# A change to a kernel

A Trainium2 kernel in raw Bass. Each change is traced through the code before it is run; then its result is given, and at the end why.

## The inputs

From the reference program:

~~~python
kernel_name = 'mk_flamingo_gated_d4_seqx_r8_02ba48'
~~~

The reference program's inputs, by name, type and shape:

~~~text
x: float32 [16, 64, 256]
ctx_2048: float32 [16, 64, 256]
itok_BxS_0_1023: int32 [16, 64]
mask_BxS2_bk0: bool [16, 64]
g_xattn: float32 [4]
g_ffn: float32 [4]
L0_xattn_Wq: float32 [512, 64]
L0_xattn_Wkv: float32 [1024, 64]
L0_xattn_Wout: float32 [64, 512]
L0_xattn_bout: float32 [64]
L0_ffn_W_up: float32 [16, 448, 256]
L0_ffn_W_gate: float32 [16, 448, 256]
L0_ffn_W_down: float32 [16, 256, 448]
L0_ffn_gate_inp: float32 [16, 256]
L1_xattn_W_kvc: float32 [256, 64]
L1_xattn_W_dq: float32 [256, 96]
L1_xattn_W_uq: float32 [96, 2048]
L1_xattn_W_qr: float32 [96, 1024]
L1_xattn_W_uk: float32 [64, 2048]
L1_xattn_W_kr: float32 [64, 64]
L1_xattn_W_uv: float32 [64, 2048]
L1_xattn_W_o: float32 [2048, 256]
L1_ffn_gate_w: float32 [32, 256]
L1_ffn_gate_b: float32 [32]
L1_ffn_w_gate: float32 [32, 256, 128]
L1_ffn_b_gate: float32 [32, 128]
L1_ffn_w_up: float32 [32, 256, 128]
L1_ffn_b_up: float32 [32, 128]
L1_ffn_w_down: float32 [32, 128, 256]
L1_ffn_b_down: float32 [32, 256]
L2_ffn_classifier_w: float32 [12, 256]
L2_ffn_e_score_correction_bias: float32 [12]
L2_ffn_gate_w: float32 [8, 128, 256]
L2_ffn_up_w: float32 [8, 128, 256]
L2_ffn_down_w: float32 [8, 256, 128]
L3_xattn_ln_w: float32 [256]
L3_xattn_ln_b: float32 [256]
L3_xattn_wq: float32 [2048, 256]
L3_xattn_wq_scale: float32 []
L3_xattn_q_in_scale: float32 [256]
L3_xattn_wqx: float32 [2048, 256]
L3_xattn_wqx_scale: float32 []
L3_xattn_qx_in_scale: float32 [256]
L3_xattn_wk: float32 [1024, 256]
L3_xattn_wk_scale: float32 []
L3_xattn_k_in_scale: float32 [256]
L3_xattn_wv: float32 [1024, 256]
L3_xattn_wv_scale: float32 []
L3_xattn_v_in_scale: float32 [256]
L3_xattn_w_kv_x: float32 [2048, 256]
L3_xattn_qln_w: float32 [128]
L3_xattn_qln_b: float32 [128]
L3_xattn_kln_w: float32 [128]
L3_xattn_kln_b: float32 [128]
L3_xattn_qxln_w: float32 [128]
L3_xattn_qxln_b: float32 [128]
L3_xattn_kxln_w: float32 [128]
L3_xattn_kxln_b: float32 [128]
L3_xattn_wproj: float32 [256, 4096]
L3_xattn_proj_w_scale: float32 []
L3_xattn_proj_in_scale: float32 []
L3_xattn_proj_smooth: float32 [4096]
L3_ffn_w_gate: float32 [256, 1024]
L3_ffn_w_up: float32 [256, 1024]
L3_ffn_w_down: float32 [1024, 256]
~~~

## The kernel

This version passes the check below. Parts that the changes do not touch are left out, as marked.

~~~python
from contextlib import ExitStack
import concourse.bass as bass
from concourse import mybir
F32 = mybir.dt.float32
BF16 = mybir.dt.bfloat16
I32 = mybir.dt.int32
U32 = mybir.dt.uint32
U8 = mybir.dt.uint8
U16 = mybir.dt.uint16
ALU = mybir.AluOpType
ACT = mybir.ActivationFunctionType
X = mybir.AxisListType.X
P = 128
TOKENS, D = 1024, 256
TILES = TOKENS // P
# ... lines 16 to 24 left out
def r32(ap):
    return ap.bitcast(mybir.dt.float32r)
PRODUCTS = ((0, 0), (0, 1), (1, 0))
def tile_of(t, i):
    return t[:, bass.ts(i, 1), :].rearrange("p a n -> p (a n)")
class Steps:
    def __init__(self, eng, sem):
        self.eng, self.sem, self.n, self.turn = eng, sem, 0, 0
    def link(self, ins):
        ins.then_inc(self.sem, 1)
        self.n += 1
        self.eng.wait_ge(self.sem, self.turn + self.n)
    def loop(self, i, per_turn):
        self.turn, self.first, self.per_turn = i * per_turn, self.n, per_turn
    def end(self, turns):
        assert self.n == self.first + self.per_turn, (self.n - self.first)
        self.n, self.turn = self.first + turns * self.per_turn, 0
class Counter:
    def __init__(self, sem, base):
        self.sem, self.base = sem, base
class Kit:
# ... lines 46 to 48 left out
        self.psum = ctx.enter_context(nc.psum_tensor("psum", [P, 8, BANK], F32))
    def sb(self, name, shape, dt=F32):
        return self.ctx.enter_context(self.nc.sbuf_tensor(name, shape, dt))
    def local(self, name, shape, dt=F32):
        size = 4 if dt in (F32, I32, U32) else 2 if dt == BF16 else 1
        for n in shape[1:]:
            size *= n
        t = self.nc.alloc_sbuf_tensor_at(name, shape, dt, offset=self.base + self.top)
        self.top += (size + 31) // 32 * 32
        assert self.base + self.top <= 229000, (name, self.base + self.top)
        return t
    def sem(self, name):
        return self.ctx.enter_context(self.nc.semaphore(name))
# ... lines 62 to 64 left out
        sem, base = self.shared[name]
# ... lines 66 to 69 left out
    def banks(self, i, k):
        return self.psum[:, i:i + k, :].rearrange("p k n -> p (k n)")
def norm_stage(k, feature_major, parts=None):
# ... lines 73 to 78 left out
    x, xn, xnT, psum = k.x, k.xn, k.xnT, k.psum
    def vector(v, st):
# ... lines 81 to 88 left out
        for t in range(TILES):
            v.tensor_scalar(xn[:, t, :], x[:, t, :], k.mean_var[:, t, 0:1], k.rstd[:, t:t + 1],
                            ALU.subtract, ALU.mult).then_inc(rows_ready.sem, 1)
        v.wait_ge(rows_ready.sem, rows_ready.base + TILES)
        if parts:
            both, high, low = parts
            for m in range(TILES // 2):
                c = slice(m * PAIR, (m + 1) * PAIR)
                v.wait_ge(high.sem, high.base + m + 1)
                v.tensor_tensor(r32(both[:, 1, :, c]), psum[:, m, :].rearrange("p (h n) -> p h n", h=2), both[:, 0, :, c],
                                ALU.subtract).then_inc(low.sem, 1)
# ... lines 100 to 104 left out
    def scalar(a):
        if parts:
            both, high, low = parts
            for m in range(TILES // 2):
                a.wait_ge(turned.sem, turned.base + 2 * m + 2)
                a.copy(r32(both[:, 0, :, m * PAIR:(m + 1) * PAIR]), psum[:, m, :].rearrange("p (h n) -> p h n", h=2)
                       ).then_inc(high.sem, 1)
        elif feature_major:
            for t in range(TILES):
                a.wait_ge(turned.sem, turned.base + t + 1)
                a.copy(xnT[:, :, t * P:(t + 1) * P], psum[:, t % 2, 0:2 * P].rearrange("p (h n) -> p h n", h=2)
                       ).then_inc(copied.sem, 1)
            a.wait_ge(copied.sem, copied.base + TILES)
    def tensor(pe):
        pe.wait_ge(rows_ready.sem, rows_ready.base + (1 if feature_major else TILES))
        if parts:
            for t in range(TILES):
                pe.wait_ge(rows_ready.sem, rows_ready.base + t + 1)
                for h in range(2):
                    at = h * PAIR + (t % 2) * P
                    ins = pe.transpose(psum[:, t // 2, at:at + P], xn[:, t, h * P:(h + 1) * P], k.ident[:, :])
                ins.then_inc(turned.sem, 1)
        elif feature_major:
            for t in range(TILES):
                pe.wait_ge(rows_ready.sem, rows_ready.base + t + 1)
                if t >= 2:
                    pe.wait_ge(copied.sem, copied.base + t - 1)
                for h in range(2):
                    ins = pe.transpose(psum[:, t % 2, h * P:(h + 1) * P], xn[:, t, h * P:(h + 1) * P], k.ident[:, :])
                ins.then_inc(turned.sem, 1)
            pe.wait_ge(copied.sem, copied.base + TILES)
    return dict(vector=vector, gpsimd=gpsimd, scalar=scalar, tensor=tensor)
def l0_attention(k):
    nc, psum, ins, gate = k.nc, k.psum, k.ins, k.gate
    HEADS, HD = 8, 64
    UNITS = 4 * HEADS
    TURNS, DEPTH = TILES // 2, 8
    k.top = 0
    wq = k.local("l0_wq", [HD, HEADS, P])
    wk = k.local("l0_wk", [HD, HEADS, HD])
    wv = k.local("l0_wv", [HD, HEADS, HD])
    wo = k.local("l0_wo", [HD, HEADS, HD])
    bout = k.local("l0_bout", [P, 1])
# ... lines 148 to 154 stand in the diff
    nmax = k.local("l0_nmax", [P, 2, 2])
    rsum = k.local("l0_rsum", [P, 2, 4])
    scaled = k.local("l0_scaled", [P, 2, HEADS, HD])
    out_t = k.local("l0_out_t", [P, 2, 2, P])
# ... lines 159 to 165 stand in the diff
    pv_done, half_read = k.sem("l0_pv_done"), k.sem("l0_half_read")
    out_ready, out_turned, x_added = k.sem("l0_out_ready"), k.sem("l0_out_turned"), k.sem("l0_x_added")
    def head(i, g, lag=0):
        return not isinstance(i, int) or 0 <= UNITS * i + g - lag < TURNS * UNITS
    def later(i, g, n):
        return not isinstance(i, int) or UNITS * i + g >= n
    def next_batch(i, g):
        n = g // HEADS + 1
        return n if not isinstance(i, int) or 4 * i + n < 4 * TURNS else None
    def all_stages(eng, stage, loop=lambda i: None, end=lambda: None):
        for g in range(DEPTH):
            stage(0, g)
        with eng.Fori(0, TURNS - 1) as i:
            loop(i)
            for g in range(DEPTH, DEPTH + UNITS):
                stage(i, g)
            end()
        for g in range(DEPTH, DEPTH + UNITS):
            stage(TURNS - 1, g)
    def sync(sp):
        for dst, name in ((wq, "l0_wq"), (wk, "l0_wk"), (wv, "l0_wv"), (wo, "l0_wo"), (bout, "l0_bout")):
            sp.dma_start(dst[:], ins[name]).then_inc(w_in, 16)
        def load_ctx(t, s):
            for b in range(2):
                src = ins["ctx"][bass.ts(t * 2 + b, 1)].rearrange("a s d -> (a s) d")
                for half in range(2):
                    sp.dma_start(ctx2[64 * half:64 * half + 64, s, b, :], src).then_inc(ctx_in[s], 16)
        for s in range(2):
            load_ctx(s, s)
        with sp.Fori(0, TILES // 2 - 1) as i:
            for s in range(2):
                sp.wait_ge(x_added, 2 * i + s + 2)
                load_ctx(2 * i + 2 + s, s)
# ... lines 199 to 204 stand in the diff
            c = slice(h * HD, (h + 1) * HD)
            pe.matmul(psum[:, 2, c], wq[:, h, :], wk[:, h, :], start=True, stop=True)
            last = pe.matmul(psum[0:HD, 3, c], wv[:, h, :], wo[:, h, :], start=True, stop=True)
        last.then_inc(folded, 1)
        pe.wait_ge(fold_copied, 3)
        def t_of(i, n):
            s, b = n // 2 % 2, n % 2
            if later(i, n * HEADS, 1):
                pe.wait_ge(u_copied, 4 * i + n)
            if b == 0 and later(i, n * HEADS, 1):
                pe.wait_ge(x_added, 2 * i + n // 2)
            for hp in range(4):
                last = pe.matmul(psum[:, 6 + hp // 2, 256 * (hp % 2):256 * (hp % 2) + 256],
                                 a_pad[:, b, hp * P:(hp + 1) * P], tile_of(k.xn, 2 * i + n // 2),
                                 start=True, stop=True)
            last.then_inc(t_done, 1)
        def u_of(i, n):
            s, b = n // 2 % 2, n % 2
            pe.wait_ge(ctx_in[s], 64 * (i + n // 4 + 1))
            pe.wait_ge(t_copied, 4 * i + n + 1)
            for jt in range(2):
                last = pe.matmul(psum[:, 6 + jt, :], ctx2[0:HD, s, b, jt * P:(jt + 1) * P], b_t[:, :],
                                 start=True, stop=True)
            last.then_inc(u_done, 1)
        def sim(i, g):
            n, h = divmod(g, HEADS)
# ... lines 231 to 243 stand in the diff
            if later(i, g, 2):
                pe.wait_ge(turn_copied, UNITS * i + g - 1)
            for jt in range(2):
                for it in range(2):
                    last = pe.transpose(psum[:, 2 + g % 2, 256 * jt + it * P:256 * jt + (it + 1) * P],
                                        probs[:, g % 2, it, jt * P:(jt + 1) * P], k.ident[:, :])
            last.then_inc(turned, 1)
        def pv(i, g):
            n, h = divmod(g, HEADS)
            pe.wait_ge(turn_copied, UNITS * i + g + 1)
            if h == 0:
                pe.wait_ge(u_copied, 4 * i + n + 1)
            if h % 4 == 0 and later(i, g, 1):
                pe.wait_ge(half_read, 8 * i + g // 4)
            for it in range(2):
                for jt in range(2):
                    last = pe.matmul(psum[:, 4 + it, 65 * (h % 4):65 * (h % 4) + 65],
                                     probs_t[:, g % 2, jt, it * P:(it + 1) * P], u_sb[:, n % 2, jt, h, :],
                                     start=(jt == 0), stop=(jt == 1))
            last.then_inc(pv_done, 1)
        def turn_out(i, s, made):
            pe.wait_ge(out_ready, 2 * i + s + 1)
            pe.wait_ge(u_copied, made)
            for it in range(2):
                last = pe.transpose(psum[:, 6, it * P:(it + 1) * P], out_t[:, s, it, :], k.ident[:, :])
            last.then_inc(out_turned, 1)
        def stage(i, g):
            if head(i, g):
                sim(i, g)
            if head(i, g, 1):
                turn(i, g - 1)
            if head(i, g, 2):
                pv(i, g - 2)
            n = next_batch(i, g)
            if g % HEADS == 2 and n is not None:
                t_of(i, n)
            if g % HEADS == 4 and n is not None:
                u_of(i, n)
            if g in (22, 38):
                turn_out(i, g // 38, 4 * i + (g // HEADS + 2 if n is not None else 4))
        t_of(0, 0)
        u_of(0, 0)
        all_stages(pe, stage)
    def vector(v, st):
        v.sem_inc(x_added, 1)
        def normalise(i, half):
            n, hf = divmod(half, 2)
            v.wait_ge(pv_done, UNITS * i + 4 * half + 4)
            pair = psum[:, 4:6, 0:260].rearrange("p k (h o) -> p k h o", h=4)
            st.link(v.reciprocal(rsum[:, :, :], pair[:, :, :, HD]))
            for it in range(2):
                last = v.tensor_tensor(scaled[:, it, 4 * hf:4 * hf + 4, :], pair[:, it, :, 0:HD],
                                       repeat(rsum[:, it, :], 2, HD), ALU.mult)
            last.then_inc(half_read, 1)
            if hf == 1:
                v.wait_ge(half_read, 8 * i + half + 1)
                s, b = n // 2 % 2, n % 2
                for it in range(2):
                    last = v.tensor_reduce(out_t[:, s, it, b * HD:(b + 1) * HD],
                                           scaled[:, it, :, :].rearrange("p h o -> p o h"), X, ALU.add)
                if b == 1:
                    last.then_inc(out_ready, 1)
        def add(i, s):
            v.wait_ge(out_turned, 2 * i + s + 1)
            st.link(v.tensor_scalar(upd[:, :], psum[:, 6, 0:256], bout[:, 0:1], gate, ALU.add, ALU.mult))
# ... lines 309 to 314 stand in the diff
                if later(i, g, 2):
                    v.wait_ge(probs_ready, UNITS * i + g - 1)
                v.tensor_reduce(nmax[:, g % 2, :], psum[:, g % 2, :].rearrange("p (t j) -> p t j", t=2), X,
                                ALU.max, negate=True).then_inc(nmax_ready, 1)
            if head(i, g, 1):
                v.wait_ge(turned, UNITS * i + g)
                if later(i, g, 3):
                    v.wait_ge(pv_done, UNITS * i + g - 2)
                v.tensor_copy(probs_t[:, (g - 1) % 2, :, :].rearrange("p a n -> p (a n)"),
# ... lines 324 to 331 stand in the diff
        a.wait_ge(folded, 1)
        a.copy(a_pad[0:64, 0, :], psum[0:64, 2, :]).then_inc(fold_copied, 1)
        a.copy(a_pad[64:128, 1, :], psum[64:128, 2, :]).then_inc(fold_copied, 1)
        a.copy(b_t[:, :], psum[0:64, 3, :]).then_inc(fold_copied, 1)
# ... lines 336 to 342 stand in the diff
                last = a.copy(u_sb[:, n % 2, jt, :, 0:HD], psum[:, 6 + jt, :].rearrange("p (h o) -> p h o", h=HEADS))
            last.then_inc(u_copied, 1)
        def stage(i, g):
            if head(i, g):
                a.wait_ge(nmax_ready, UNITS * i + g + 1)
                if later(i, g, 2):
                    a.wait_ge(turned, UNITS * i + g - 1)
                for it in range(2):
                    last = a.activation(probs[:, g % 2, it, :], psum[:, g % 2, 256 * it:256 * it + 256], ACT.Exp,
                                        bias=nmax[:, g % 2, it:it + 1])
                last.then_inc(probs_ready, 1)
            n = next_batch(i, g)
            if g % HEADS == 2 and n is not None:
                t_copy(i, n)
            if g % HEADS == 4 and n is not None:
                u_copy(i, n)
        t_copy(0, 0)
        u_copy(0, 0)
        all_stages(a, stage)
    return dict(sync=sync, gpsimd=gpsimd, tensor=tensor, vector=vector, scalar=scalar)
def top_mask(v, st, k, scores, E, top, buf):
    for t in range(TILES):
        ins = v.max(buf["top8"][:, t, :], scores[:, t, :])
    st.link(ins)
    for t in range(TILES):
        ins = v.max_index(buf["place"][:, t, :], buf["top8"][:, t, :], scores[:, t, :])
    st.link(ins)
    st.link(v.tensor_copy(buf["place_f"][:, :, :], buf["place"][:, :, :]))
    mask, hit = buf["mask"], buf["hit"]
    for j in range(top):
        st.link(v.tensor_tensor(mask[:, :, :] if j == 0 else hit[:, :, :], repeat(k.iota[:, 0:E], 1, TILES),
                                repeat(buf["place_f"][:, :, j], 2, E), ALU.is_equal))
        if j:
            st.link(v.tensor_tensor(mask[:, :, :], mask[:, :, :], hit[:, :, :], ALU.add))
def routed_ffn(k, name, E, H, HT, top, kind):
    nc, psum, ins, gate = k.nc, k.psum, k.ins, k.gate
    LOGITS = {"l0": E, "l1": E, "l2": 12}[kind]
# ... lines 380 to 441 left out
    def sync(sp):
# ... lines 443 to 454 left out
        with sp.Fori(0, E // 2 - 1) as i:
# ... lines 456 to 462 left out
    def tensor(pe):
        pe.wait_ge(small_in.sem, small_in.base + 16 * n_small)
        pe.wait_ge(gate_low.sem, gate_low.base + 1)
        for n in range(2):
            pe.wait_ge(xn_low.sem, xn_low.base + 2 * n + 2)
            for m, (xp, wp, h) in enumerate((a, b, h) for h in range(2) for a, b in PRODUCTS):
                last = pe.matmul(psum[:, 4 + n, :], r32(gate_w2[:, wp, h, :]), r32(xnT2[:, xp, h, n * 512:n * 512 + 512]),
# ... lines 470 to 476 left out
        def gate_up(e, s):
            pe.wait_ge(gu_low.sem, gu_low.base + e + 1)
            for u in range(NU):
# ... lines 480 to 482 left out
                for g in range(2):
                    for m, (wp, xp, h) in enumerate((a, b, h) for h in range(2) for a, b in PRODUCTS):
                        last = pe.matmul(psum[0:H, 2 * (u % 2) + g, :], r32(w_gu2[:, s, wp, h, g, ht * H:(ht + 1) * H]),
                                         r32(xnT2[:, xp, h, nh * 512:nh * 512 + 512]), start=(m == 0), stop=(m == 5))
                last.then_inc(gu_ready.sem, 1)
        def down(e, s):
            pe.wait_ge(w_dn_low.sem, w_dn_low.base + e + 1)
            pe.wait_ge(hid_low.sem, hid_low.base + NU * e + NU)
            for pair in range(4):
# ... lines 492 to 495 left out
                for half in range(2):
                    t = 2 * pair + half
                    for m, (hp, wp, ht) in enumerate((a, b, ht) for ht in range(HT) for a, b in PRODUCTS):
                        last = pe.matmul(psum[:, 4 + pair, D * half:D * half + D],
                                         r32(hid2[:, s, hp, ht, t * P:(t + 1) * P]), r32(w_dn2[:, s, wp, ht, :]),
# ... lines 501 to 513 left out
        with pe.Fori(0, E // 2 - 1) as i:
# ... lines 515 to 521 left out
    def vector(v, st):
        v.sem_inc(dn_ready.sem, 4)
        def token_weights():
# ... lines 525 to 531 left out
            if kind == "l2":
                st.link(v.tensor_reduce(total[:, :], logits[:, :, :], X, ALU.max))
                v.tensor_tensor(shifted[:, :, :], logits[:, :, :], repeat(total[:, :], 2, LOGITS), ALU.subtract
# ... lines 535 to 548 left out
            else:
                top_mask(v, st, k, logits, LOGITS, top, buf)
                v.tensor_tensor(shifted[:, :, :], logits[:, :, :], repeat(buf["top8"][:, :, 0], 2, LOGITS), ALU.subtract
# ... lines 552 to 602 left out
        if kind == "l1":
            v.wait_ge(w_turn_ready.sem, w_turn_ready.base + 2)
            flat = k.x[:, :, :].rearrange("p t d -> p (t d)")
            st.link(v.tensor_tensor(flat, flat, k.banks(4, 4), ALU.add))
# ... lines 607 to 609 left out
        with v.Fori(0, E // 2 - 1) as i:
# ... lines 611 to 621 left out
    def run(eng, prepare_gate_up, prepare_down, unit, add, after_first=lambda: None):
        def expert(e, s, turn):
            for u in range(NU):
                if u == (NU // 2 if HT > 1 else 0) and not (isinstance(e, int) and e == E - 1):
                    prepare_gate_up(e + 1, 1 - s, turn + s)
                if u == 0:
                    prepare_down(e, s, turn)
# ... lines 629 to 631 left out
        with eng.Fori(0, E // 2 - 1) as i:
# ... lines 633 to 639 left out
    def scalar(a):
        def prepare_gate_up(e, s, turn):
            a.wait_ge(w_in[s].sem, w_in[s].base + 16 * (turn + 1))
            if not (isinstance(e, int) and e < 2):
                a.wait_ge(gu_ready.sem, gu_ready.base + NU * (e - 1))
            a.copy(r32(w_gu2[:, s, 0]), w_gu[:, s]).then_inc(gu_high.sem, 1)
        def prepare_down(e, s, turn):
            a.wait_ge(w_dn_in[s].sem, w_dn_in[s].base + 16 * (turn + 1))
            if not (isinstance(e, int) and e == 0):
                a.wait_ge(dn_ready.sem, dn_ready.base + 4 * e)
            a.copy(r32(w_dn2[:, s, 0]), w_dn[:, s]).then_inc(w_dn_high.sem, 1)
        def unit(e, s, u):
# ... lines 652 to 661 left out
            a.copy(r32(hid2[:, s, 0, ht, nh * 512:nh * 512 + 512]), hid[:, u % 2, :]).then_inc(hid_high.sem, 1)
        def add(e, s):
            a.copy(w_cur_a[:, s, :], w_all[:, bass.ts(e, 1), :].rearrange("p a t -> p (a t)")).then_inc(w_cur_a_ready.sem, 1)
# ... lines 665 to 674 left out
        a.copy(r32(gate_w2[:, 0]), gate_w[:, :, :]).then_inc(gate_high.sem, 1)
        prepare_gate_up(0, 0, 0)
        for n in range(2):
            a.wait_ge(logits_t_ready.sem, logits_t_ready.base + n + 1)
            a.copy(logits_t[:, n * 512:n * 512 + 512], psum[:, 4 + n, :]).then_inc(logits_t_copied.sem, 1)
# ... lines 680 to 687 left out
    def gpsimd(g):
        def prepare_gate_up(e, s, turn):
            g.wait_ge(gu_high.sem, gu_high.base + e + 1)
            g.tensor_tensor(r32(w_gu2[:, s, 1]), w_gu[:, s], w_gu2[:, s, 0], ALU.subtract).then_inc(gu_low.sem, 1)
        def prepare_down(e, s, turn):
            g.wait_ge(w_dn_high.sem, w_dn_high.base + e + 1)
            g.tensor_tensor(r32(w_dn2[:, s, 1]), w_dn[:, s], w_dn2[:, s, 0], ALU.subtract).then_inc(w_dn_low.sem, 1)
        def unit(e, s, u):
# ... lines 696 to 698 left out
            g.tensor_tensor(r32(hid2[:, s, 1, ht, c]), hid[:, u % 2, :], hid2[:, s, 0, ht, c], ALU.subtract
# ... lines 700 to 705 left out
        g.tensor_tensor(r32(gate_w2[:, 1]), gate_w[:, :, :], gate_w2[:, 0], ALU.subtract).then_inc(gate_low.sem, 1)
# ... lines 707 to 715 left out
def l2_attention(k):
    psum, ins, gate = k.psum, k.ins, k.gate
# ... lines 718 to 751 left out
    def vector(v, st):
# ... lines 753 to 755 left out
        st.link(v.tensor_scalar(off[:, :, :], mask[:, :, :], 1.0, -NEG, ALU.subtract, ALU.mult))
        v.wait_ge(scores_ready, 1)
        scores = psum[:, 2, :].rearrange("p (t s) -> p t s", t=TILES)
        st.link(v.tensor_tensor(probs[:, :, :], scores, mask[:, :, :], ALU.mult))
        st.link(v.scalar_tensor_tensor(probs[:, :, :], probs[:, :, :], SCALE, off[:, :, :], ALU.mult, ALU.add))
        st.link(v.tensor_reduce(stat[:, :], probs[:, :, :], X, ALU.max))
        v.tensor_tensor(probs[:, :, :], probs[:, :, :], repeat(stat[:, :], 2, S), ALU.subtract
# ... lines 763 to 770 left out
        st.link(v.scalar_tensor_tensor(flat, k.banks(4, 4), gate, flat, ALU.mult, ALU.add))
    def scalar(a):
# ... lines 773 to 775 left out
        a.copy(probs_t[:, :], psum[0:S, 3:5, :].rearrange("p a n -> p (a n)")).then_inc(turn_copied, 1)
    return dict(sync=sync, tensor=tensor, vector=vector, scalar=scalar)
def l1_attention(k):
    psum, ins, gate = k.psum, k.ins, k.gate
# ... lines 780 to 815 left out
    zeroed, cur_ready = k.sem("l1a_zeroed"), k.sem("l1a_cur_ready")
# ... lines 817 to 828 left out
    def tensor(pe):
# ... lines 830 to 881 left out
        def scores(t, s):
# ... lines 883 to 890 left out
        def turn(t, s):
# ... lines 892 to 899 left out
        def attend(t, s):
# ... lines 901 to 904 left out
        def project_out(t, s):
# ... lines 906 to 910 left out
        def tile(t, s, more=True):
            scores(t, s)
            if more:
                queries(t + 1, 1 - s, 0)
            turn(t, s)
            attend(t, s)
            if more:
                queries(t + 1, 1 - s, 1)
            project_out(t, s)
        queries(0, 0, 0)
        queries(0, 0, 1)
        with pe.Fori(0, TILES // 2 - 1) as i:
# ... lines 923 to 927 left out
    def gpsimd(g):
# ... lines 929 to 931 left out
        g.wait_ge(zeroed, 1)
# ... lines 933 to 941 left out
        with g.Fori(0, TILES // 2 - 1) as i:
            stage(2 * i + 2, 0)
            stage(2 * i + 3, 1)
    def vector(v, st):
        v.sem_inc(added, 1)
        v.memset(kv_diag[0:S, :, L:P], 0.0)
        v.memset(kv_diag[S:P, :, 0:L], 0.0).then_inc(zeroed, 1)
        v.wait_ge(loaded, 16 * len(loads))
        st.link(v.tensor_copy(seg[:, :], seg_in[:, :]))
        st.link(v.tensor_tensor(off[:, :, :], repeat(k.iota64[:, :], 1, BATCHES), repeat(seg[:, :], 2, S), ALU.subtract))
        st.link(v.tensor_scalar(good[:, :, :], off[:, :, :], 0.0, None, ALU.is_le))
        st.link(v.scalar_tensor_tensor(good[:, :, :], off[:, :, :], -8.0, good[:, :, :], ALU.is_ge, ALU.mult))
        st.link(v.tensor_scalar(off[:, :, :], good[:, :, :], 1.0, -NEG, ALU.subtract, ALU.mult))
# ... lines 955 to 971 left out
        def shift(t, s):
            for b in range(2):
# ... lines 974 to 980 left out
                v.tensor_tensor(p, p, repeat(stat[:, b, :], 2, S), ALU.subtract).then_inc(shifted_ready, 1)
        def divide(t, s):
# ... lines 983 to 992 left out
        def tile(t, s, more=True):
            shift(t, s)
            divide(t, s)
# ... lines 996 to 1002 left out
        with v.Fori(0, TILES // 2 - 1) as i:
# ... lines 1004 to 1010 left out
    def scalar(a):
        a.wait_ge(s_kv, 1)
        a.copy(kcat[0:L, :], psum[0:L, 0:2, :].rearrange("p a n -> p (a n)")).then_inc(s_kv_c, 1)
        a.wait_ge(s_qc, 1)
        a.copy(qc[:, :], psum[0:QC, 2:4, :].rearrange("p a n -> p (a n)")).then_inc(s_qc_c, 1)
        a.wait_ge(s_a, 1)
        a.copy(aq[:, :, 0:L], psum[0:QC, 4:6, :].rearrange("p a (h n) -> p (a h) n", n=L)).then_inc(s_a_c, 1)
        a.wait_ge(s_kv, 2)
        for half in (slice(0, S), slice(S, P)):
            last = a.copy(kv_diag[half, :, half], psum[half, 6:8, :].rearrange("p a (b n) -> p (a b) n", n=L))
        last.then_inc(s_kv_c, 1)
        a.wait_ge(s_b, 1)
        a.copy(b2[:, :, :].rearrange("p h n -> p (h n)"), k.banks(4, 4)).then_inc(s_b_c, 1)
        a.preload_act_table(ACT.Exp)
        def queries(t, s, hf):
            a.wait_ge(q_ready, 2 * t + hf + 1)
            for b in range(2):
                src = psum[0:L, 0:2, :].rearrange("p a (h b n) -> p (a h) b n", b=2, n=S)
                last = a.copy(q[0:L, s, b, 8 * hf:8 * hf + 8, :], src[:, :, b, :])
            last.then_inc(q_abs_copied, 1)
        def exp(t, s):
# ... lines 1032 to 1034 left out
        def copies(t, s):
            for b in range(2):
                a.wait_ge(turned, 2 * t + b + 1)
                a.copy(probs_t[:, b, :], psum[:, 6 + b, :]).then_inc(turn_copied, 1)
        def head_outputs(t, s):
            for b in range(2):
                a.wait_ge(av_ready, 2 * t + b + 1)
                a.copy(o_cat[:, :, b, :], psum[:, 4 + b, :].rearrange("p (h n) -> p h n", n=S)).then_inc(av_copied, 1)
        def tile(t, s, more=True):
            exp(t, s)
# ... lines 1045 to 1052 left out
        with a.Fori(0, TILES // 2 - 1) as i:
# ... lines 1054 to 1063 left out
def l3_attention(k):
    psum, ins, gate = k.psum, k.ins, k.gate
# ... lines 1066 to 1090 left out
    ctx2 = k.local("l3a_ctx2", [P, 2, 2, TOKENS])
# ... lines 1092 to 1107 left out
    consts_ready, ctx_ready, zeroed = k.sem("l3a_consts_ready"), k.sem("l3a_ctx_ready"), k.sem("l3a_zeroed")
# ... lines 1109 to 1121 left out
    def sync(sp):
# ... lines 1123 to 1130 left out
        with sp.Fori(0, G // 2 - 1) as i:
# ... lines 1132 to 1148 left out
    def steps_of(i, n, table):
        for step, lag in table:
            if not known(i) or 0 <= TURN * i + n - lag < UNITS:
                step(i, n - lag)
# ... lines 1153 to 1155 left out
    def all_stages(eng, stage, loop=lambda i: None, end=lambda: None):
        for n in range(DEPTH):
            stage(0, n)
        with eng.Fori(0, G // 2 - 1) as i:
# ... lines 1160 to 1165 left out
    def tensor(pe):
# ... lines 1167 to 1188 left out
        def project(i, n):
# ... lines 1190 to 1198 left out
            for bank, cols, lhs, w in ((0, slice(0, 256), 0, w_q), (0, slice(256, 512), 1, w_q),
                                       (1, slice(0, 128), 2, w_k), (1, slice(128, 256), 3, w_k),
                                       (1, slice(256, 512), None, w_k)):
                if lhs is None:
                    pairs = [(ctx2[:, a, h, c], w[:, s, b, h, cols]) for h in range(2) for a, b in PRODUCTS]
                else:
                    pairs = [(xq[:, lhs, h, c], w[:, s, b, h, cols]) for h in range(2) for b in range(2)]
                for m, (lhsT, rhs) in enumerate(pairs):
                    last = pe.matmul(psum[:, bank, cols], r32(lhsT), r32(rhs), start=(m == 0), stop=(m == len(pairs) - 1))
            last.then_inc(proj_ready, 1)
        def turn(i, n):
# ... lines 1210 to 1216 left out
        def scores(i, n):
            pe.wait_ge(turn_copied, TURN * i + n + 1)
            if old(i, n, 1):
                pe.wait_ge(shift_ready, TURN * i + n)
            for ty in range(2):
                for b in range(2):
                    last = pe.matmul(psum[:, 4, (2 * ty + b) * S:(2 * ty + b + 1) * S], q_t[:, n % 2, ty, b, :],
                                     k_t[:, n % 2, ty, b * S:(b + 1) * S], start=True, stop=True)
            last.then_inc(scores_ready, 1)
        def turn_probs(i, n):
            pe.wait_ge(probs_ready, TURN * i + n + 1)
            if old(i, n, 1):
                pe.wait_ge(p_copied, TURN * i + n)
            for ty in range(2):
                last = pe.transpose(psum[:, 5, ty * P:(ty + 1) * P], probs[:, n % 2, ty, :], k.ident[:, :])
            last.then_inc(p_turned, 1)
        def attend(i, n):
            pe.wait_ge(p_copied, TURN * i + n + 1)
            if old(i, n, 1):
                pe.wait_ge(av_read, TURN * i + n)
            for ty in range(2):
                last = pe.matmul(psum[:, 6, 256 * ty:256 * ty + 256], values[:, n % VALUE_SLOTS, ty, :],
                                 probs_t[:, n % 2, ty, :, :, :].rearrange("p h b n -> p (h b n)"), start=True, stop=True)
            last.then_inc(av_ready, 1)
        def project_out(i, n):
            if n % TILES == 0:
                pe.wait_ge(out_low, 2 * i + n // TILES + 1)
            pe.wait_ge(cat_ready, TURN * i + n + 1)
            if old(i, n, 1):
                pe.wait_ge(added, TILES + TURN * i + n)
            for j in range(4):
                for part in range(2):
                    last = pe.matmul(psum[:, 7, 0:D], r32(cat_q[:, n % 2, j, :]), r32(w_out2[:, n // TILES % 2, part, j, :]),
                                     start=(j == 0 and part == 0), stop=(j == 3 and part == 1))
            last.then_inc(out_ready, 1)
        def stage(i, n):
            steps_of(i, n, ((project, 0),))
# ... lines 1254 to 1260 stand in the diff
                centre(i, g, j)
        all_stages(pe, stage)
    def gpsimd(g_):
        g_.memset(probs_t[:, :, :, :, :, :], 0.0).then_inc(zeroed, 1)
        g_.wait_ge(ln_stats, 1)
        g_.tensor_tensor(k.rstd[:, :], k.var[:, :], k.minus_half[:, :], ALU.pow).then_inc(ln_root, 1)
        def out_weights(i, g):
            g_.wait_ge(out_high, 2 * i + g + 1)
            g_.tensor_tensor(r32(w_out2[:, g % 2, 1]), w_out[:, g % 2], w_out2[:, g % 2, 0], ALU.subtract
                             ).then_inc(out_low, 1)
        def root(i, n):
            g_.wait_ge(ssum_ready, TURN * i + n + 1)
            g_.tensor_tensor(rstd[:, n % 2, :], ssum[:, n % 2, :], k.minus_half[:, 0:6], ALU.pow).then_inc(rstd_ready, 1)
        def normalise(i, n):
            g_.wait_ge(rstd_ready, TURN * i + n + 1)
            if old(i, n, 2):
                g_.wait_ge(turned, TURN * i + n - 1)
            g_.tensor_tensor(normed[:, n % 2, :, :], proj[:, n % 2, :, :], repeat(rstd[:, n % 2, :], 2, P), ALU.mult
                             ).then_inc(normed_ready, 1)
        def scale_probs(i, n):
            g_.wait_ge(sum_ready, TURN * i + n + 1)
            g_.tensor_tensor(four(probs, n), four(probs, n), repeat(stat[:, n % 2, :], 2, S), ALU.mult
                             ).then_inc(probs_ready, 1)
        def quantised_heads(i, n):
            g_.wait_ge(cat_shifted, TURN * i + n + 1)
            if old(i, n, 2):
                g_.wait_ge(out_ready, TURN * i + n - 1)
            g_.tensor_tensor(r32(cat_q[:, n % 2, :, :].rearrange("p j n -> p (j n)")), shifted[:, n % 2, :],
                             power[:, n % 2, :], ALU.subtract).then_inc(cat_ready, 1)
        def stage(i, n):
            for m in more_inputs(i, n):
                quantised_inputs(m)
            steps_of(i, n, ((quantised_heads, 6), (scale_probs, 4), (root, 1), (normalise, 1)))
            g = group_of(i, n)
            if n % TILES == 7 and g is not None:
                out_weights(i, g)
        out_weights(0, 0)
        def quantised_inputs(m):
            se, h, c = XQ_BLOCKS[m]
            g_.wait_ge(xq_shifted, m + 1)
            g_.tensor_tensor(r32(xq[:, se, h, c:c + 512]), shifted[:, m % 2, :], power[:, m % 2, :], ALU.subtract
# ... lines 1302 to 1305 left out
    def vector(v, st):
# ... lines 1307 to 1314 left out
        for t in range(TILES):
            last = v.tensor_scalar(k.xn[:, t, :], k.xn[:, t, :], k.mean_var[:, t, 0:1], k.rstd[:, t:t + 1],
                                   ALU.subtract, ALU.mult)
# ... lines 1318 to 1325 left out
        v.tensor_tensor(r32(ctx2[:, 1]), k.ctxT[:, :, :], ctx2[:, 0], ALU.subtract).then_inc(ctx_ready, 1)
        v.wait_ge(ln_copied, TILES)
        def mean_square(i, n):
# ... lines 1329 to 1332 left out
        def shift(i, n):
# ... lines 1334 to 1339 left out
            v.tensor_tensor(four(probs, n), src, repeat(stat[:, n % 2, :], 2, S), ALU.subtract).then_inc(shift_ready, 1)
        def divide(i, n):
# ... lines 1342 to 1344 left out
        def quantise_heads(i, n):
# ... lines 1346 to 1349 left out
            if old(i, n, 2):
                v.wait_ge(cat_ready, TURN * i + n - 1)
            quantise(v, st, y[:, :], clipped[:, :], power[:, n % 2, :], shifted[:, n % 2, :]).then_inc(cat_shifted, 1)
            v.wait_ge(cat_shifted, TURN * i + n + 1)
        def add(i, n):
            t = n % TILES
            v.wait_ge(out_ready, TURN * i + n + 1)
            v.wait_ge(added, TURN * i + n + 1)
            v.scalar_tensor_tensor(k.x[:, t, :], psum[:, 7, 0:D], out_scale[:, 0:1], k.x[:, t, :], ALU.mult, ALU.add
                                   ).then_inc(added, 1)
        def low_weights(i, g, j):
            s, (dst, col, scale) = g % 2, CHUNKS[j]
            v.wait_ge(w_high, 6 * (2 * i + g) + j + 1)
            if scale is None:
                last = v.tensor_tensor(r32(dst[:, s, 1, :, col:col + P]), psum[:, 5, 256:512].rearrange("p (h n) -> p h n", h=2),
                                       dst[:, s, 0, :, col:col + P], ALU.subtract)
            else:
                for h in range(2):
                    last = v.scalar_tensor_tensor(r32(dst[:, s, 1, h, col:col + P]), psum[:, 5, 256 + h * P:256 + (h + 1) * P],
                                                  w_scale[:, h, scale:scale + 1], dst[:, s, 0, h, col:col + P],
                                                  ALU.mult, ALU.subtract)
            last.then_inc(w_low, 1)
        def value_weights(i, g):
            s = g % 2
            v.wait_ge(w_in[s], 64 * (i + g // 2 + 1))
            if not (known(i) and 2 * i + g < 2):
                v.wait_ge(proj_ready, TILES * (2 * i + g - 1))
            for h in range(2):
                v.tensor_scalar(r32(w_k[:, s, 0, h, P:2 * P]), raw_v[:, s, 0, h, :], w_scale[:, h, 3:4], None, ALU.mult)
            st.link(v.tensor_copy(r32(w_k[:, s, 0, :, 3 * P:4 * P]), raw_v[:, s, 1, :, :]))
            for h in range(2):
                v.scalar_tensor_tensor(r32(w_k[:, s, 1, h, P:2 * P]), raw_v[:, s, 0, h, :], w_scale[:, h, 3:4],
                                       w_k[:, s, 0, h, P:2 * P], ALU.mult, ALU.subtract)
            v.tensor_tensor(r32(w_k[:, s, 1, :, 3 * P:4 * P]), raw_v[:, s, 1, :, :],
                            w_k[:, s, 0, :, 3 * P:4 * P], ALU.subtract).then_inc(wv_ready, 1)
        def smooth_weights(i, g):
            st.link(v.reciprocal(smooth_r[:, g % 2, :], smooth[:, g % 2, :]))
# ... lines 1387 to 1393 stand in the diff
            if j == -1:
                value_weights(i, g)
            if j == 5:
                smooth_weights(i, g)
            if 0 <= j < 6:
                low_weights(i, g, j)
        value_weights(0, 0)
        smooth_weights(0, 0)
        def quantise_inputs(m):
            se, h, c = XQ_BLOCKS[m]
            st.link(v.tensor_scalar(y[:, :], k.xnT[:, h, c:c + 512], in_recip[:, h, se:se + 1], None, ALU.mult))
            if m >= 2:
                v.wait_ge(xq_ready, m - 1)
            quantise(v, st, y[:, :], clipped[:, :], power[:, m % 2, :], shifted[:, m % 2, :]).then_inc(xq_shifted, 1)
            v.wait_ge(xq_shifted, m + 1)
            if m == len(XQ_BLOCKS) - 1:
                v.wait_ge(xq_ready, m + 1)
        for m in range(XQ_FIRST):
            quantise_inputs(m)
            if m < 6:
                low_weights(0, 0, m)
        v.sem_inc(added, TILES)
        all_stages(v, stage, lambda i: st.loop(i, TURN * 6 + 2 * 2), lambda: st.end(G // 2 - 1))
        v.wait_ge(added, TILES + UNITS)
    def scalar(a):
        a.copy(r32(ctx2[:, 0]), k.ctxT[:, :, :]).then_inc(ctx_ready, 1)
        a.wait_ge(loaded, 16 * len(small))
        for t in range(TILES):
            a.wait_ge(ln_turned, t + 1)
            for h in range(2):
                last = a.activation(k.xnT[:, h, t * P:(t + 1) * P], psum[:, t % 2, h * P:(h + 1) * P], ACT.Identity,
                                    scale=vec_in[:, h, 0:1], bias=vec_in[:, h, 1:2])
            last.then_inc(ln_copied, 1)
        a.wait_ge(consts_ready, 1)
        a.preload_act_table(ACT.Exp)
        a.wait_ge(zeroed, 1)
        def high_weights(i, g, j):
# ... lines 1431 to 1434 left out
            if scale is None:
                last = a.copy(r32(dst[:, s, 0, :, col:col + P]), psum[:, 5, 256:512].rearrange("p (h n) -> p h n", h=2))
            else:
                for h in range(2):
                    last = a.mul(r32(dst[:, s, 0, h, col:col + P]), psum[:, 5, 256 + h * P:256 + (h + 1) * P],
                                 w_scale[:, h, scale:scale + 1])
            last.then_inc(w_high, 1)
        def out_weights(i, g):
# ... lines 1443 to 1445 left out
            a.copy(r32(w_out2[:, g % 2, 0]), w_out[:, g % 2]).then_inc(out_high, 1)
        def squared(i, n):
            a.wait_ge(proj_ready, TURN * i + n + 1)
            if old(i, n, 2):
                a.wait_ge(normed_ready, TURN * i + n - 1)
            if old(i, n, VALUE_SLOTS):
                a.wait_ge(av_ready, TURN * i + n - VALUE_SLOTS + 1)
            pairs = psum[:, 1, :].rearrange("p (a b d) -> p a b d", a=2, b=2)
            a.copy(proj[:, n % 2, 0:4, :], psum[:, 0, :].rearrange("p (j d) -> p j d", j=4))
            a.copy(values[:, n % VALUE_SLOTS, :, :], pairs[:, :, 1, :])
            a.copy(proj[:, n % 2, 4:6, :], pairs[:, :, 0, :]).then_inc(proj_read, 1)
            a.wait_ge(proj_read, TURN * i + n + 1)
            if old(i, n, 2):
                a.wait_ge(ssum_ready, TURN * i + n - 1)
            a.activation(squares[:, n % 2, :, :], proj[:, n % 2, :, :], ACT.Square).then_inc(squares_ready, 1)
        def queries_keys(i, n):
            a.wait_ge(turned, TURN * i + n + 1)
            if old(i, n, 2):
                a.wait_ge(scores_ready, TURN * i + n - 1)
            for ty in range(2):
                src = psum[:, 2, 256 * ty:256 * ty + 256].rearrange("p (h b n) -> p b h n", h=2, b=2)
                last = a.activation(q_t[:, n % 2, ty, :, :].rearrange("p b (h n) -> p b h n", h=2), src, ACT.Identity,
                                    scale=head_in[:, 2 * ty:2 * ty + 1], bias=head_in[:, 2 * ty + 1:2 * ty + 2])
            for ty in range(2):
                last = a.activation(k_t[:, n % 2, ty, :], psum[:, 3, ty * P:(ty + 1) * P], ACT.Identity,
                                    scale=head_in[:, 4 + 2 * ty:5 + 2 * ty], bias=head_in[:, 5 + 2 * ty:6 + 2 * ty])
            last.then_inc(turn_copied, 1)
        def exp(i, n):
            a.wait_ge(shift_ready, TURN * i + n + 1)
            m = probs[:, n % 2, :, :].rearrange("p t n -> p (t n)")
            a.activation(m, m, ACT.Exp, scale=SCALE).then_inc(exp_ready, 1)
        def probs_copy(i, n):
            a.wait_ge(p_turned, TURN * i + n + 1)
            if old(i, n, 2):
                a.wait_ge(av_ready, TURN * i + n - 1)
            for b in range(2):
                rows = slice(b * S, (b + 1) * S)
                last = a.copy(probs_t[rows, n % 2, :, :, b, :],
# ... lines 1484 to 1490 stand in the diff
            if 0 <= j < 6:
                high_weights(i, g, j)
            if j == 6:
                out_weights(i, g)
        out_weights(0, 0)
        for j in range(6):
            high_weights(0, 0, j)
        all_stages(a, stage)
    return dict(sync=sync, gpsimd=gpsimd, tensor=tensor, vector=vector, scalar=scalar)
def l3_ffn(k):
    psum, ins, gate = k.psum, k.ins, k.gate
    CH, W = 256, 2
    UNITS = TOKENS // CH * W
    k.top = 0
    w_gu = k.local("l3f_w_gu", [P, 2, 2, W, 4, P])
    w_dn = k.local("l3f_w_dn", [P, W, 4, D])
    act_sb = k.local("l3f_act", [P, 2, 2, CH])
    h_all = k.local("l3f_h_all", [P, 4, CH])
    mag = k.local("l3f_mag", [P, 4, CH])
    near = k.local("l3f_near", [P, 3, CH], BF16)
    skip = k.local("l3f_skip", [P, 2, CH], BF16)
    far = k.local("l3f_far", [P, CH], BF16)
    rank = k.local("l3f_rank", [P, 4, CH], BF16)
    hid = k.local("l3f_hid", [P, 2, W, 4, CH])
    loaded, gu_ready, act_ready, h_ready = (k.sem("l3f_loaded"), k.sem("l3f_gu_ready"), k.sem("l3f_act_ready"),
                                            k.sem("l3f_h_ready"))
    mag_ready, hid_ready, dn_ready, h_free = (k.sem("l3f_mag_ready"), k.sem("l3f_hid_ready"), k.sem("l3f_dn_ready"),
                                              k.sem("l3f_h_free"))
    def sync(sp):
        sp.dma_start(w_gu[:], ins["l3f_w_gu"]).then_inc(loaded, 16)
        sp.dma_start(w_dn[:], ins["l3f_w_dn"]).then_inc(loaded, 16)
    def tensor(pe):
        pe.wait_ge(loaded, 32)
        def gate_up(n):
            c, w = divmod(n, W)
            for pair in range(2):
# ... lines 1527 to 1547 left out
    def vector(v, st):
        for n in range(UNITS):
# ... lines 1550 to 1563 left out
            v.tensor_tensor(rank[:, 2, :], near[:, 2, :], skip[:, 0, :], ALU.subtract)
            st.link(v.tensor_tensor(rank[:, 3, :], near[:, 2, :], skip[:, 1, :], ALU.add))
            v.tensor_tensor(rank[:, 0, :], rank[:, 0, :], far[:, :], ALU.add)
            v.tensor_tensor(rank[:, 1, :], rank[:, 1, :], near[:, 0, :], ALU.subtract)
            v.tensor_tensor(rank[:, 2, :], rank[:, 2, :], near[:, 1, :], ALU.subtract)
# ... lines 1569 to 1577 left out
        st.link(v.scalar_tensor_tensor(flat, k.banks(4, 4), gate, flat, ALU.mult, ALU.add))
# ... lines 1579 to 1626 left out
def build(nc, ins, out, which=range(8)):
    with ExitStack() as ctx:
# ... lines 1629 to 1644 left out
        for n, (name, make, gate, feature_major) in enumerate(stage_list(k, which)):
# ... lines 1646 to 1649 left out
        last = end_stage(k)
        block = ctx.enter_context(nc.Block())
        @block.sync
        def _(sp):
            first["sync"](sp)
            for n, (norm, stage) in enumerate(stages):
# ... lines 1656 to 1661 left out
        def _(g):
            first["gpsimd"](g)
            for n, (norm, stage) in enumerate(stages):
# ... lines 1665 to 1670 left out
        def _(pe):
            first["tensor"](pe)
            for n, (norm, stage) in enumerate(stages):
# ... lines 1674 to 1678 left out
        def _(v):
            st = Steps(v, dve_step)
            first["vector"](v, st)
            for n, (norm, stage) in enumerate(stages):
# ... lines 1683 to 1686 left out
        def _(a):
            first["scalar"](a)
            for n, (norm, stage) in enumerate(stages):
# ... lines 1690 to 1693 left out
def host_arrays(inputs):
# ... lines 1695 to 1715 left out
    def widened(w):
        return np.concatenate([w, np.zeros((w.shape[0], P - w.shape[1]), w.dtype)], 1)
# ... lines 1718 to 1754 left out
    for n, name in enumerate(("wq_scale", "wqx_scale", "wk_scale", "wv_scale", "proj_w_scale", "proj_in_scale")):
# ... lines 1756 to 1784 left out
~~~

## The check

Each version is built for the chip and then run in the instruction-level simulator with its race detector on. The run must end, and the outputs must be finite and agree with the reference within bounds. A version can fail by a data race, a semaphore race, a deadlock, NaN or inf, wrong values, a read of memory that it has not written, or a refusal by the build. The simulator fills memory that was never written with NaN and refuses most reads of bytes that still belong to an earlier tile. The race detector takes semaphore waits and drains, with what follows from them, as order. Queue order serves between TensorE's matmuls and transposes, except in the row-tile case below; on another engine it does not order a compute instruction's write after an earlier compute instruction's read, whatever the distance. It also counts as data races, when nothing orders them, two engines on one PSUM bank and 32-partition quadrant, reads included; two matmuls from different row tiles of one tiling mode into one bank and quadrant; and two Pool instructions in which different Q7 cores both read or both write the same 16 partitions, the cores being counted from each operand's start partition. A wait on an engine's compute instruction covers its earlier compute instructions. Most reads of SBUF or PSUM bytes last written under another tensor's name are refused, padding included.

## Change 1, to the kernel above

~~~diff
--- before.py
+++ after.py
@@ -148,7 +148,8 @@
     a_pad = k.local("l0_a_pad", [P, 2, HEADS * HD])
     b_t = k.local("l0_b_t", [HD, HEADS * HD])
     ctx2 = k.local("l0_ctx2", [P, 2, 2, 256])
-    t_sb = k.local("l0_t", [P, 2, 4, 256])
+    ctx_parts = k.local("l0_ctx_parts", [P, 2, 2, 2, 256])
+    t_sb = k.local("l0_t", [P, 2, 2, 4, 256])
     u_sb = k.local("l0_u", [P, 2, 2, HEADS, HD + 1])
     probs = k.local("l0_probs", [P, 2, 2, 256])
     probs_t = k.local("l0_probs_t", [P, 2, 2, 256])
@@ -159,7 +160,8 @@
     upd = k.local("l0_upd", [P, 256])
     w_in, ctx_in = k.sem("l0_w_in"), [k.sem("l0_ctx_in0"), k.sem("l0_ctx_in1")]
     zeroed, folded, fold_copied = k.sem("l0_zeroed"), k.sem("l0_folded"), k.sem("l0_fold_copied")
-    t_done, t_copied = k.sem("l0_t_done"), k.sem("l0_t_copied")
+    t_done, t_high, t_copied = k.sem("l0_t_done"), k.sem("l0_t_high"), k.sem("l0_t_copied")
+    ctx_high, ctx_split = k.sem("l0_ctx_high"), k.sem("l0_ctx_split")
     u_done, u_copied = k.sem("l0_u_done"), k.sem("l0_u_copied")
     sim_ready, nmax_ready, probs_ready = k.sem("l0_sim_ready"), k.sem("l0_nmax_ready"), k.sem("l0_probs_ready")
     turned, turn_copied = k.sem("l0_turned"), k.sem("l0_turn_copied")
@@ -199,6 +201,17 @@
     def gpsimd(g):
         g.memset(a_pad[:], 0.0).then_inc(zeroed, 1)
         g.memset(u_sb[:], 1.0).then_inc(zeroed, 1)
+        def split(t, s, turn):
+            g.wait_ge(ctx_in[s], 64 * (turn + 1))
+            g.tensor_tensor(r32(ctx_parts[:, s, 0]), ctx2[:, s, :, :], ctx2[:, s, :, :], ALU.max).then_inc(ctx_high, 1)
+            g.wait_ge(ctx_high, t + 1)
+            g.tensor_tensor(r32(ctx_parts[:, s, 1]), ctx2[:, s, :, :], ctx_parts[:, s, 0], ALU.subtract
+                            ).then_inc(ctx_split, 1)
+        split(0, 0, 0)
+        split(1, 1, 0)
+        with g.Fori(0, TILES // 2 - 1) as i:
+            split(2 * i + 2, 0, i + 1)
+            split(2 * i + 3, 1, i + 1)
     def tensor(pe):
         pe.wait_ge(w_in, 5 * 16)
         for h in range(HEADS):
@@ -231,13 +244,15 @@
             s, b = n // 2 % 2, n % 2
             if h == 0:
                 pe.wait_ge(t_copied, 4 * i + n + 1)
+                pe.wait_ge(ctx_split, 2 * i + n // 2 + 1)
             if later(i, g, 2):
                 pe.wait_ge(probs_ready, UNITS * i + g - 1)
             r = slice(64 * (h % 2), 64 * (h % 2) + 64)
             for it in range(2):
-                last = pe.matmul(psum[:, g % 2, 256 * it:256 * it + 256],
-                                 t_sb[r, n % 2, h // 2, it * P:(it + 1) * P], ctx2[r, s, b, :],
-                                 start=True, stop=True)
+                for m, (tp, cp) in enumerate(PRODUCTS):
+                    last = pe.matmul(psum[:, g % 2, 256 * it:256 * it + 256],
+                                     r32(t_sb[r, n % 2, tp, h // 2, it * P:(it + 1) * P]), r32(ctx_parts[r, s, cp, b, :]),
+                                     start=(m == 0), stop=(m == 2))
             last.then_inc(sim_ready, 1)
         def turn(i, g):
             pe.wait_ge(probs_ready, UNITS * i + g + 1)
@@ -309,6 +324,10 @@
             xt = tile_of(k.x, 2 * i + s)
             v.tensor_tensor(xt, xt, upd[:, :], ALU.add).then_inc(x_added, 1)
             v.wait_ge(x_added, 2 * i + s + 2)
+        def t_low(i, n):
+            v.wait_ge(t_high, 4 * i + n + 1)
+            v.tensor_tensor(r32(t_sb[:, n % 2, 1, :, :].rearrange("p a n -> p (a n)")), k.banks(6, 2),
+                            t_sb[:, n % 2, 0, :, :].rearrange("p a n -> p (a n)"), ALU.subtract).then_inc(t_copied, 1)
         def stage(i, g):
             if head(i, g):
                 v.wait_ge(sim_ready, UNITS * i + g + 1)
@@ -324,8 +343,12 @@
                               k.bank(2 + (g - 1) % 2)).then_inc(turn_copied, 1)
             if head(i, g, 2) and (g - 2) % 4 == 3:
                 normalise(i, (g - 2) // 4)
+            n = next_batch(i, g)
+            if g % HEADS == 3 and n is not None:
+                t_low(i, n)
             if g in (23, 39):
                 add(i, g // 39)
+        t_low(0, 0)
         all_stages(v, stage, lambda i: st.loop(i, 8 + 2), lambda: st.end(TURNS - 1))
     def scalar(a):
         a.wait_ge(zeroed, 2)
@@ -336,7 +359,7 @@
         a.preload_act_table(ACT.Exp)
         def t_copy(i, n):
             a.wait_ge(t_done, 4 * i + n + 1)
-            a.copy(t_sb[:, n % 2, :, :].rearrange("p a n -> p (a n)"), k.banks(6, 2)).then_inc(t_copied, 1)
+            a.copy(r32(t_sb[:, n % 2, 0, :, :].rearrange("p a n -> p (a n)")), k.banks(6, 2)).then_inc(t_high, 1)
         def u_copy(i, n):
             a.wait_ge(u_done, 4 * i + n + 1)
             for jt in range(2):
@@ -1254,7 +1277,7 @@
             g, j = group_of(i, n), n % TILES - 1
             if j > 0 and g is not None:
                 pe.wait_ge(w_low, 6 * (2 * i + g) + j)
-            steps_of(i, n, ((turn_probs, 5), (scores, 3), (turn, 2), (project_out, 7), (attend, 5)))
+            steps_of(i, n, ((turn_probs, 5), (scores, 3), (project_out, 7), (turn, 2), (attend, 5)))
             if 0 <= j < 6 and g is not None:
                 if not (known(i) and TURN * i + n < 5):
                     pe.wait_ge(p_copied, TURN * i + n - 4)
@@ -1387,7 +1410,7 @@
         def stage(i, n):
             for m in more_inputs(i, n):
                 quantise_inputs(m)
-            steps_of(i, n, ((quantise_heads, 6), (divide, 4), (mean_square, 1), (shift, 3), (add, 7)))
+            steps_of(i, n, ((quantise_heads, 6), (shift, 3), (divide, 4), (mean_square, 1), (add, 7)))
             g, j = group_of(i, n), n % TILES - 1
             if g is None:
                 return
@@ -1484,7 +1507,7 @@
                               psum[rows, 5, 0:256].rearrange("p (t h n) -> p t h n", t=2, h=2))
             last.then_inc(p_copied, 1)
         def stage(i, n):
-            steps_of(i, n, ((squared, 0), (probs_copy, 5), (queries_keys, 2), (exp, 3)))
+            steps_of(i, n, ((probs_copy, 5), (squared, 0), (queries_keys, 2), (exp, 3)))
             g, j = group_of(i, n), n % TILES - 1
             if g is None:
                 return
~~~

### Trace

1. The hunks in order.
- Hunk 1: new SBUF tensor `ctx_parts` [P, slot, part, b, 256]; `t_sb` gains a part axis.
- Hunk 2: new semaphores `t_high`, `ctx_high`, `ctx_split`.
- Hunk 3: Pool runs `split` for 8 tiles, reading `ctx2` and writing `ctx_parts`.
- Hunk 4: `sim` waits on `ctx_split` and does three r32 products per `it` into bank g % 2.
- Hunks 5 and 6: Vector gains `t_low`, called once before the stages and then at g % 8 == 3. It reads banks 6-7, writes `t_sb` part 1 and increments `t_copied`.
- Hunk 7: the Scalar copy writes part 0 and increments `t_high`.
- Hunks 8, 9, 10: in l3, the order of `steps_of` changes on tensor, vector and scalar.

2. Space. `ctx_parts` takes 8 x 256 x 4 = 8192 bytes and `t_sb` grows by 8192. The l0 locals now total about 69 KB per partition above `base`. `base` is left out, but 69 KB is far from 229000 unless the persistent buffers are huge. Three semaphores join a count that is left out.

3. Shapes. `ctx_parts[:, s, 0]` is [P, 2, 256], like `ctx2[:, s, :, :]`. `ctx_parts[r, s, cp, b, :]` is [64, 256] and `t_sb[r, n % 2, tp, h // 2, ...]` is [64, 128], both on the same start partition 0 or 64. `t_sb[:, n % 2, 1]` flattens to 1024 columns, and `k.banks(6, 2)` is 2 x 512. `t_low` has one PSUM and one SBUF input, within the Trainium skill's PSUM rule of at most one PSUM tensor input for VectorE. Pool touches SBUF only. Every r32 operand of `sim` was written through r32: the `max`, the two subtracts and the Scalar copy.

4. Pool `split`. Does the second instruction read part 0 too early? `g.wait_ge(ctx_high, t + 1)` stands between them: tile 0 waits for 1, tile 1 for 2, and loop trip i = 2 waits for 7 and 8. All operands start at partition 0, so each core keeps its own 16 partitions. Data arrival: `ctx_in[s]` at 64 * (turn + 1) is four DMAs of 16 per tile, all landed; trip i = 2 waits for 256, the fourth load. Closed.

5. Is `ctx2` slot s reloaded while Pool reads it? Sync waits for `x_added` >= 2i + s + 2. That value follows `add` of tile 2i + s, which follows `out_turned`, `out_ready`, `pv_done` and, behind them, the `sim` that waited for `ctx_split` >= tile + 1. That count covers both Pool reads. Closed by `pe.wait_ge(ctx_split, 2 * i + n // 2 + 1)`.

6. Is `ctx_parts` slot s overwritten under `sim`? Tile 2 is split only after `ctx_in[0]` reaches 128, and that load was issued after `x_added` >= 2, when all the sims of tile 0 have finished. At g = 32 the batch is n = 4 and PE waits for `ctx_split` >= 2i + 3, which is tile 2i + 2 in slot 0. The index agrees. The load is issued after the Vector's g = 23, well before g = 32, so no cycle arises.

7. `t_sb` reuse. Batch n is copied at g = 8(n-1) + 2, into the slot of batch n-2, whose last sim is at g = 8(n-1) - 1. Scalar waits for `t_done`, from `t_of`, which PE issues after those sims, and a wait on an engine's compute instruction covers its earlier compute instructions. `t_low` waits for `t_high`, so it inherits the order. `t_copied` counts one per batch as before, now from Vector: values 1 to 16.

8. Banks 6 and 7. Could Scalar and Vector read together? `v.wait_ge(t_high, 4 * i + n + 1)` puts Vector after the copy. `u_of` overwrites only after `t_copied`, and the next Scalar read follows `u_done`. `turn_out` at g = 22 waits for `u_copied` >= 4i + 4 (batch 3, g = 20), and at g = 38 for 4i + 6, or for 4i + 4 in the last turn. `add` at 23 and 39 is followed by `t_of` at 26 and at 10 of the next turn, which wait for `x_added` >= 2i + 2 and 2i + 1 in their own turns. Clean.

9. Deadlock in l0. At the start PE does `t_of(0,0)`, Scalar `t_copy`, Vector `t_low(0,0)`, then PE `u_of(0,0)`. In steady state these are PE at stage 2, Scalar at 2, Vector at 3, PE at 4. Vector stage 3 needs `sim_ready` and `turned` of PE stage 3, neither of which waits for `t_copied` of this batch. PE stage 4 runs `u_of` last, after `sim`, `turn` and `pv`. In the last turn `next_batch(3, 26)` is None on all engines. The per-turn `8 + 2` is unchanged, since `t_low` makes no link. Closed.

10. Matmul groups and row tiles. The start at m == 0 for `it` = 1 clears the bits of the whole bank, but the group at `it` = 0 has already ended. Head g uses row tile g % 2 and bank g % 2, so two row tiles never share a bank. Numerically, high*high plus two cross products omits only low*low, which is small.

11. l3 tensor order: `turn_probs(n-5)`, `scores(n-3)`, `project_out(n-7)`, `turn(n-2)`, `attend(n-5)`. `project_out` needs `cat_ready` of n-7 (Pool stage n-1) and `added` of n-8 (Vector stage n-1). Neither needs `turn(n-2)`. It writes bank 7, and the `turn` result read by Scalar is in banks 2 and 3. `attend` needs `p_copied` of n-5 and `av_read` of n-6, which follow `turn_probs` and the earlier `attend`.

12. l3 vector order: `shift(n-3)` now precedes `divide(n-4)`. Does `shift` overwrite `stat` or `probs` of unit n-5, same slot, under Pool's `scale_probs` or PE's transpose? `scores_ready` of n-3 comes from PE after `turn_probs(n-5)`, which waited for `probs_ready`; the printed tensor order keeps that pair. `divide(n-4)` uses the other slot and waits for an exp of the previous Scalar stage. The bodies of `shift` and `divide` are partly left out; the printed lines index `stat` by n % 2. `mean_square(n-1)` needs squares from Scalar stage n-1. No cycle.

13. l3 scalar order: `probs_copy(n-5)` now stands before `squared(n)`. It waits for `p_turned`, made by PE after `project(n)`. Does `project(n)` need `squared(n)`? Its wait is left out, but overwriting banks 0 and 1 needs only `proj_read` of n-1, from Scalar stage n-1. `av_ready` of n-7, for the slot, comes from PE stage n-2. Bank 5 against Vector's `low_weights`: PE waits `w_low` for chunk j-1 before `turn_probs`, up to j = 6, which orders the reads. `centre` still waits for `p_copied` of n-5. Closed.

14. Weighing. No fault appears in the printed lines. The riskiest new access is the Pool read of `ctx2` and write of `ctx_parts` against reload and `sim`, closed by the `ctx_split` wait together with `x_added` and `ctx_in`. What remains is unseen: the semaphore total, placement of later locals, and hidden l3 bodies. The forecast is a pass.

Verdict before the run: it passes the check (chance of passing: 82 in 100).

### Result

The version was refused by the build.

~~~text
AssertionError: tensor_tensor on nc.gpsimd: max with in0 dt.float32, in1 dt.float32 and out dt.float32r has no Pool-engine datapath: with a floating-point out the Pool engine runs only pow, or add, subtract and mult on floating-point inputs (neuron-cc: NCC_IBIR766 "the Pool engine only supports pow/add/subtract/mult for float TensorTensor", or NCC_IXCG966 / NCC_IXCG083 when in0 is a 32- or 64-bit integer); use nc.vector.tensor_tensor
  line 1684, in build: @block.gpsimd
  line 1692, in _: stage["gpsimd"](g)
  line 210, in gpsimd: split(0, 0, 0)
  line 206, in split: g.tensor_tensor(r32(ctx_parts[:, s, 0]), ctx2[:, s, :, :], ctx2[:, s, :, :], ALU.max).then_inc(ctx_high, 1)
~~~

## Trying a fix

The build refuses the first instruction of `split`, reached through `split(0, 0, 0)`: `max` on `nc.gpsimd` with two float32 inputs and a float32r output. With a floating-point output a `tensor_tensor` on the Pool engine runs only pow, or add, subtract and mult on floating-point inputs. Change 1 wrote the high part as `ALU.max` of `ctx2[:, s, :, :]` with itself, only to round it; step 3 of the trace looked at shapes and memory, not at the operation. The repair can round the same values through r32 with an operation from that list. A product with 1.0 is exact before the rounding, and keeps the high part, its waits and its counts on Pool. It needs ones that are written before they are read, and a wait on Pool itself, since its queue gives no such order. The other new Pool operation, `subtract`, is on the list.

~~~diff
--- before.py
+++ after.py
@@ -150,4 +150,5 @@
     ctx2 = k.local("l0_ctx2", [P, 2, 2, 256])
     ctx_parts = k.local("l0_ctx_parts", [P, 2, 2, 2, 256])
+    ones = k.local("l0_ones", [P, 2])
     t_sb = k.local("l0_t", [P, 2, 2, 4, 256])
     u_sb = k.local("l0_u", [P, 2, 2, HEADS, HD + 1])
@@ -200,9 +201,12 @@
                 load_ctx(2 * i + 2 + s, s)
     def gpsimd(g):
+        g.memset(ones[:], 1.0)
         g.memset(a_pad[:], 0.0).then_inc(zeroed, 1)
         g.memset(u_sb[:], 1.0).then_inc(zeroed, 1)
+        g.wait_ge(zeroed, 2)
         def split(t, s, turn):
             g.wait_ge(ctx_in[s], 64 * (turn + 1))
-            g.tensor_tensor(r32(ctx_parts[:, s, 0]), ctx2[:, s, :, :], ctx2[:, s, :, :], ALU.max).then_inc(ctx_high, 1)
+            g.tensor_tensor(r32(ctx_parts[:, s, 0]), ctx2[:, s, :, :], repeat(ones[:, :], 2, 256), ALU.mult
+                            ).then_inc(ctx_high, 1)
             g.wait_ge(ctx_high, t + 1)
             g.tensor_tensor(r32(ctx_parts[:, s, 1]), ctx2[:, s, :, :], ctx_parts[:, s, 0], ALU.subtract
~~~

`mult` is on the list in the message, and l3 already gives Pool a `repeat` operand of this form. `ones` is [P, 2], so the repeat is [P, 2, 256] like both other operands. Its memset precedes the two that `g.wait_ge(zeroed, 2)` counts, so the wait covers it; `zeroed` still ends at 2. The new tensor takes 32 bytes. The main risk is a fault in the rest of change 1 that the refusal hid, above all the l3 reordering with its left-out bodies. Chance of passing: 83 in 100.

The patched version passed the check.

The run confirms that the build accepts `ALU.mult` with the repeated `ones` on Pool and that the check passes; the patched version was not run on a chip. The patch cures the fault for the check and keeps every part of the change. `g.wait_ge(zeroed, 2)` also holds the first `split` until the memsets of `a_pad` and `u_sb` are done, which that read does not need. The l3 reordering passed only together with the rest, and no run tested it alone.

## Why change 1 failed

The rule that decides the case comes from the message: which operations a Pool `tensor_tensor` may run when its output is floating-point. It is applied when the instruction is created, before any ordering or arithmetic matters. Before the change these lines did not exist; the printed high parts were made by Scalar (`a.copy`, `a.mul`) or on Vector, and Pool only subtracted them to form the low parts.

On a chip. The build refuses this version, so no program exists and nothing reaches a chip.

The trace in hindsight. Step 3 went wrong. It closed operand legality with "Pool touches SBUF only", checking memory, shape and the r32 views but never the ALU operation against the engine. Step 4 then examined the same instruction only for order, data arrival and start partitions.

The printed code gave a hint: the Pool `tensor_tensor` calls shown elsewhere use `ALU.subtract`, `ALU.mult` and `ALU.pow`, and `ALU.max` appears with Pool only in the added line. That makes `max` the operation to question, though the pattern alone proves no rule; the rule itself is stated by the message.

Step 14 named the right instructions as the riskiest, but weighed them only against the reload and `sim`. Its statement that no fault appears in the printed lines is false, since the refused `ALU.max` stands in the added lines. Nothing in the runs speaks against the ordering that steps 4 to 6 traced, as the patched version keeps those waits and passes.

To carry over. When a change adds a Pool `tensor_tensor` with a floating-point output, check the ALU operation itself: only `pow`, or add, subtract and mult on floating-point inputs, are accepted. An operation that no other printed Pool instruction uses deserves that question first.
